# A change to a kernel

A Trainium2 kernel in Tile for eight cores. Each change is traced through the code before it is run; then its result is given, and at the end why.

## The inputs

From the reference program:

~~~python
kernel_name = 'mk_xattn_ffn_d1_seqx_r4_76f07a'
~~~

The reference program's inputs, by name, type and shape, before any split over the cores:

~~~text
x: bfloat16 [4, 1024, 256]
ctx_1024: bfloat16 [4, 77, 256]
L0_xattn_Wq: bfloat16 [256, 256]
L0_xattn_bq: bfloat16 [256]
L0_xattn_Wk: bfloat16 [256, 16]
L0_xattn_bk: bfloat16 [16]
L0_xattn_Wv: bfloat16 [256, 16]
L0_xattn_bv: bfloat16 [16]
L0_xattn_Wo: bfloat16 [256, 256]
L0_xattn_bo: bfloat16 [256]
L0_ffn_W1: bfloat16 [256, 1024]
L0_ffn_b1: bfloat16 [1024]
L0_ffn_W2: bfloat16 [1024, 256]
L0_ffn_b2: bfloat16 [256]
~~~

## The kernel

This version passes the check below.

~~~python
from contextlib import ExitStack
from concourse import mybir
from concourse.libnrt import PhysicalAddress, logical_to_physical_core_id, get_dma_mask_from_physical
BF = mybir.dt.bfloat16
F32 = mybir.dt.float32
AF = mybir.ActivationFunctionType
ALU = mybir.AluOpType
ET = mybir.EngineType
D, H, DK, S, NK = 256, 16, 16, 512, 77
GH = 8
CW, NCH = 128, 5
INTER = 1024
EPS = 1e-5
NT = 4
def input_shard_spec():
    return {"x": (("core_a", "core_b"), "hbm", None), "ctx_1024": (("core_a", "core_b"), None, None)}
def chunk_heads(c):
    lo, hi = c * CW, min((c + 1) * CW, GH * NK) - 1
    return lo // NK, hi // NK + 1
class Kernel:
    T0, P, FL = 5.9, 2.1, 0.6
    Q = ((2.0, 2.6, 3.4, 3.75, 4.1, 4.5, 5.1),
         (4.6, 5.2, 5.8, 6.1, 6.4, 6.8, 7.2),
         (6.0, 6.6, 7.1, 7.3, 7.5, 7.8, 8.3),
         (6.8, 7.5, 8.0, 9.2, 9.4, 9.7, 10.1))
    def __init__(self, tc, ins, out, st):
        self.tc, self.nc, self.ins, self.out = tc, tc.nc, ins, out
        self.const = st.enter_context(tc.sbuf_pool(name="const", bufs=1))
        self.work = st.enter_context(tc.sbuf_pool(name="work", bufs=4))
        self.ps_tp = st.enter_context(tc.psum_pool(name="ps_tp", bufs=2))
        self.ps_mm = st.enter_context(tc.psum_pool(name="ps_mm", bufs=2))
        self.ps_s = st.enter_context(tc.psum_pool(name="ps_s", bufs=3))
        self.ps_o = st.enter_context(tc.psum_pool(name="ps_o", bufs=1))
        self.events = []
    def at(self, time, fn, *args):
        self.events.append((time, len(self.events), fn, args))
    def emit(self):
        for _, _, fn, args in sorted(self.events, key=lambda e: e[:2]):
            fn(*args)
        self.events = []
    def setup(self):
        nc, ins, const = self.nc, self.ins, self.const
        nc.scalar.preload_act_table_set("natural_log_exp_and_others")
        warm = const.tile([128, 512], BF, name="warm")
        nc.vector.memset(warm[:], 0.0)
        ctx_sb = const.tile([128, D], BF, name="ctx_sb")
        nc.vector.memset(ctx_sb[64:128, :], 0.0)
        brow = const.tile([32, 128], BF, name="brow")
        nc.vector.memset(brow[:], 0.0)
        bqrow = const.tile([32, 128], BF, name="bqrow")
        nc.vector.memset(bqrow[:], 0.0)
        xv = ins["x"][0].rearrange("(p t) d -> p t d", t=NT)
        self.x = [const.tile([128, D], BF, name=f"x{t}") for t in range(NT)]
        wk = const.tile([128, 2, DK], BF, name="wk")
        wv = const.tile([128, 2, DK], BF, name="wv")
        self.wq = const.tile([128, 2, D], BF, name="wq")
        bkr = const.tile([1, GH, DK], BF, name="bkr")
        bv_bc = const.tile([128, DK], BF, name="bv_bc")
        bo_bc = const.tile([128, D], BF, name="bo_bc")
        self.wo = const.tile([128, 2, D], BF, name="wo")
        self.w1 = const.tile([128, 2, INTER], BF, name="w1")
        self.w2 = const.tile([128, 8, D], BF, name="w2")
        b2_bc = const.tile([128, D], BF, name="b2_bc")
        def cols(name):
            return ins[name].rearrange("(c p) n -> p c n", p=128)
        nc.sync.dma_start(out=self.x[0][:], in_=xv[:, 0, :])
        nc.sync.dma_start(out=ctx_sb[0:NK, :], in_=ins["ctx_1024"][0])
        nc.sync.dma_start(out=wk[:], in_=cols("L0_xattn_Wk"))
        nc.sync.dma_start(out=self.wq[:], in_=cols("L0_xattn_Wq"))
        nc.sync.dma_start(out=bqrow[0:2, :], in_=ins["L0_xattn_bq"].rearrange("(c p) -> c p", p=128))
        nc.sync.dma_start(out=self.x[1][:], in_=xv[:, 1, :])
        nc.sync.dma_start(out=wv[:], in_=cols("L0_xattn_Wv"))
        nc.sync.dma_start(out=bv_bc[:], in_=ins["L0_xattn_bv"][None, :].broadcast_to([128, DK]))
        nc.sync.dma_start(out=self.x[2][:], in_=xv[:, 2, :])
        nc.sync.dma_start(out=self.x[3][:], in_=xv[:, 3, :])
        nc.sync.dma_start(out=self.wo[:], in_=cols("L0_xattn_Wo"))
        nc.sync.dma_start(out=bo_bc[:], in_=ins["L0_xattn_bo"][None, :].broadcast_to([128, D]))
        nc.sync.dma_start(out=self.w1[:], in_=cols("L0_ffn_W1"))
        nc.sync.dma_start(out=self.w2[:], in_=cols("L0_ffn_W2"))
        nc.sync.dma_start(out=b2_bc[:], in_=ins["L0_ffn_b2"][None, :].broadcast_to([128, D]))
        ident = self.ident = const.tile([128, 128], BF, name="ident")
        nc.gpsimd.memset(ident[:], 1.0)
        nc.gpsimd.affine_select(out=ident[:], in_=ident[:], pattern=[[-1, 128]], compare_op=ALU.is_equal,
                                fill=0.0, base=0, channel_multiplier=1)
        self.eps = const.tile([128, 1], F32, name="eps")
        nc.gpsimd.memset(self.eps[:], EPS)
        nc.gpsimd.dma_start(out=bkr[:], in_=ins["L0_xattn_bk"][None, None, :].broadcast_to([1, GH, DK]))
        nc.gpsimd.dma_start(out=brow[0:8, :], in_=ins["L0_ffn_b1"].rearrange("(c p) -> c p", p=128))
        mask1 = const.tile([128, GH], BF, name="mask1")
        nc.gpsimd.memset(mask1[:], 1.0)
        nc.gpsimd.affine_select(out=mask1[:], in_=mask1[:], pattern=[[-16, GH]], compare_op=ALU.is_ge,
                                fill=0.0, base=0, channel_multiplier=1)
        nc.gpsimd.affine_select(out=mask1[:], in_=mask1[:], pattern=[[16, GH]], compare_op=ALU.is_ge,
                                fill=0.0, base=15, channel_multiplier=-1)
        ones = const.tile([1, 128], BF, name="ones")
        nc.gpsimd.memset(ones[:], 1.0)
        self.kbd = const.tile([128, NCH * CW], BF, name="kbd")
        nc.gpsimd.memset(self.kbd[:, GH * NK:], 0.0)
        vext = const.tile([128, NCH, DK + 1], BF, name="vext")
        nc.gpsimd.memset(vext[:, :, DK:DK + 1], 1.0)
        mask2 = const.tile([128, NCH, GH], BF, name="mask2")
        nc.gpsimd.memset(mask2[:], 1.0)
        nc.gpsimd.affine_select(out=mask2[:], in_=mask2[:], pattern=[[CW, NCH], [-NK, GH]], compare_op=ALU.is_ge,
                                fill=0.0, base=0, channel_multiplier=1)
        nc.gpsimd.affine_select(out=mask2[:], in_=mask2[:], pattern=[[-CW, NCH], [NK, GH]], compare_op=ALU.is_ge,
                                fill=0.0, base=NK - 1, channel_multiplier=-1)
        self.brow, self.bqrow, self.wk, self.wv, self.bkr, self.ones, self.mask1, self.mask2 = brow, bqrow, wk, wv, bkr, ones, mask1, mask2
        self.vext, self.bv_bc, self.bo_bc, self.b2_bc, self.ctx_sb, self.warm = vext, bv_bc, bo_bc, b2_bc, ctx_sb, warm
    def warmup(self, n, w=512):
        nc = self.nc
        for i in range(n):
            wps = self.ps_s.tile([128, 512], F32, name="wps", tag="s")
            nc.tensor.matmul(wps[:, 0:w], self.warm[:, 0:128], self.warm[:, 0:w], start=True, stop=True)
    def plan_setup(self):
        nc, const, at = self.nc, self.const, self.at
        wkr = const.tile([128, 2, GH, DK], BF, name="wkr")
        ctxT = const.tile([128, 2, 3, NK], BF, name="ctxT")
        ctxTf = ctxT[:].rearrange("p c r k -> p c (r k)")
        kbdv = self.kbd[:, 0:GH * NK].rearrange("p (h k) -> p h k", k=NK)
        bcol = self.bcol = const.tile([128, 32], F32, name="bcol")
        self.vbd = const.tile([128, NCH, GH, DK + 1], BF, name="vbd")
        self.xb = [const.tile([128, D], BF, name=f"xb{t}") for t in range(NT)]
        self.nb1 = const.tile([128, 4], F32, name="nb1")
        b1r = const.tile([128, 4, 128], BF, name="b1r")
        self.b2x = const.tile([128, D], F32, name="b2x")
        d = {}
        def ctx_tp():
            d["cps"] = self.ps_tp.tile([128, 2, 128], BF, name="cps", tag="tp")
            for c in range(2):
                nc.tensor.transpose(d["cps"][:, c, :], self.ctx_sb[:, c * 128:(c + 1) * 128], self.ident[:])
        def k_mm():
            kps = d["kps"] = self.ps_mm.tile([128, NK], F32, name="kps", tag="mm")
            for c in range(2):
                nc.tensor.matmul(kps[:], wkr[:, c].rearrange("p r d -> p (r d)"), ctxTf[:, c, 0:NK],
                                 start=(c == 0), stop=False)
            nc.tensor.matmul(kps[:], self.bkr[:].rearrange("a r d -> a (r d)"), self.ones[:, 0:NK], start=False, stop=True)
        def kbd_part(h0, h1):
            nc.vector.tensor_tensor(
                out=kbdv[:, h0:h1, :], in0=d["kps"][:].unsqueeze(1).broadcast_to([128, h1 - h0, NK]),
                in1=self.mask1[:, h0:h1].unsqueeze(2).broadcast_to([128, h1 - h0, NK]), op=ALU.mult)
        bqcol = self.bqcol = const.tile([128, 32], F32, name="bqcol")
        def brow_tp(src, name):
            d[name] = self.ps_tp.tile([128, 32], BF, name=name, tag="tp")
            nc.tensor.transpose(d[name][:], src[:], self.ident[0:32, 0:32])
        def v_mm():
            vps = d["vps"] = self.ps_mm.tile([128, NCH, DK], F32, name="vps", tag="mm")
            for ch in range(NCH):
                off = (ch * CW) % NK
                for c in range(2):
                    nc.tensor.matmul(vps[:, ch, :], ctxTf[:, c, off:off + CW], self.wv[:, c, :],
                                     start=(c == 0), stop=(c == 1))
        def v_ext():
            nc.vector.tensor_tensor(out=self.vext[:, :, 0:DK], in0=d["vps"][:],
                                    in1=self.bv_bc[:].unsqueeze(1).broadcast_to([128, NCH, DK]), op=ALU.add)
        def v_bd():
            nc.gpsimd.tensor_tensor(
                out=self.vbd[:], in0=self.vext[:].unsqueeze(2).broadcast_to([128, NCH, GH, DK + 1]),
                in1=self.mask2[:].unsqueeze(3).broadcast_to([128, NCH, GH, DK + 1]), op=ALU.mult)
        def xb(t):
            nc.gpsimd.tensor_tensor(out=self.xb[t][:], in0=self.x[t][:], in1=self.bo_bc[:], op=ALU.add)
        def b1_prep():
            nc.gpsimd.tensor_scalar(out=self.nb1[:], in0=bcol[:, 0:4], scalar1=-1.0, scalar2=None, op0=ALU.mult)
            nc.gpsimd.tensor_copy(b1r[:], bcol[:, 0:4].unsqueeze(2).broadcast_to([128, 4, 128]))
        def b2_mm():
            d["b2"] = self.ps_mm.tile([128, D], F32, name="b2ps", tag="mm")
            for m in range(4):
                nc.tensor.matmul(d["b2"][:], b1r[:, m, :], self.w2[:, m, :], start=(m == 0), stop=(m == 3))
        T0 = self.T0
        at(0.0, self.warmup, 5)
        at(2.95, self.warmup, 2, 256)
        at(3.8, self.warmup, 3, 256)
        at(4.6, self.warmup, 3, 256)
        at(5.2, self.warmup, 2, 256)
        at(2.5, lambda: nc.vector.tensor_copy(wkr[:], self.wk[:].unsqueeze(2).broadcast_to([128, 2, GH, DK])))
        at(2.9, ctx_tp)
        at(3.3, lambda: nc.scalar.copy(out=ctxT[:, :, 0], in_=d["cps"][:, :, 0:NK]))
        at(3.6, lambda: nc.gpsimd.tensor_copy(ctxT[:, :, 1:3], ctxT[:, :, 0:1].broadcast_to([128, 2, 2, NK])))
        at(3.6, k_mm)
        at(4.1, kbd_part, 0, 4)
        at(3.8, brow_tp, self.bqrow, "bqps")
        at(4.0, lambda: nc.vector.tensor_copy(bqcol[:], d["bqps"][:]))
        at(4.9, brow_tp, self.brow, "bps")
        at(4.45, kbd_part, 4, 8)
        at(5.45, lambda: nc.vector.tensor_copy(bcol[:], d["bps"][:]))
        at(5.05, v_mm)
        at(5.55, v_ext)
        at(5.7, v_bd)
        for t in range(NT):
            at(5.71 + .01 * t, xb, t)
        at(5.705, b1_prep)
        at(T0 + 4.0, b2_mm)
        at(T0 + 4.6, lambda: nc.vector.tensor_tensor(out=self.b2x[:], in0=d["b2"][:], in1=self.b2_bc[:], op=ALU.add))
    def plan_tile(self, t):
        nc, work, at = self.nc, self.work, self.at
        d = {}
        def ln(name, src, when):
            stats = work.tile([128, 6], F32, name=f"st_{name}", tag="st")
            mv = work.tile([128, 2], F32, name=f"mv_{name}", tag="mv")
            rstd = work.tile([128, 1], F32, name=f"rs_{name}", tag="rs")
            z = work.tile([128, D], BF, name=f"z_{name}", tag="z")
            def bn():
                nc.vector.bn_stats(out=stats[:], in_=src())
                nc.vector.bn_aggr(out=mv[:], in_=stats[:])
            def rs():
                nc.scalar.activation(out=rstd[:], in_=mv[:, 1:2], func=AF.Ln, bias=self.eps[:, 0:1], scale=1.0)
                nc.scalar.activation(out=rstd[:], in_=rstd[:], func=AF.Exp, scale=-0.5)
            def zz():
                nc.vector.tensor_scalar(out=z[:], in0=src(), scalar1=mv[:, 0:1], scalar2=rstd[:],
                                        op0=ALU.subtract, op1=ALU.mult)
            at(when[0], bn)
            at(when[1], rs)
            at(when[2], zz)
            return z
        def transposed(src, name, when):
            dst = work.tile([128, 2, 128], BF, name=f"t_{name}", tag=f"t{name[0]}")
            def tp():
                d[name] = self.ps_tp.tile([128, 2, 128], BF, name=f"tp_{name}", tag="tp")
                for c in range(2):
                    nc.tensor.transpose(d[name][:, c, :], src[:, c * 128:(c + 1) * 128], self.ident[:])
            at(when[0], tp)
            at(when[1], lambda: nc.scalar.copy(out=dst[:], in_=d[name][:]))
            return dst
        tau = self.T0 + self.P * t
        q0 = self.Q[t]
        z1 = ln(f"a{t}", lambda: self.x[t][:], q0[0:3])
        zt = transposed(z1, f"a{t}", q0[3:5])
        qt = work.tile([128, 2, 128], BF, name=f"qt{t}", tag="qt")
        pt = work.tile([128, 2 * NCH, 128], BF, name=f"pt{t}", tag="pt")
        on = work.tile([128, D], BF, name=f"on{t}", tag="on")
        y1 = work.tile([128, D], BF, name=f"y1_{t}", tag="y1")
        y1b = work.tile([128, D], F32, name=f"y1b{t}", tag="y1b")
        ht = work.tile([128, 8, 128], BF, name=f"ht{t}", tag="ht")
        def q_mm():
            d["q"] = self.ps_mm.tile([128, 2, 128], F32, name=f"qps{t}", tag="mm")
            for m in range(2):
                for c in range(2):
                    nc.tensor.matmul(d["q"][:, m, :], self.wq[:, c, m * 128:(m + 1) * 128], zt[:, c, :],
                                     start=(c == 0), stop=(c == 1))
        at(q0[5], q_mm)
        at(q0[6], lambda: nc.vector.tensor_tensor(
            out=qt[:], in0=d["q"][:], in1=self.bqcol[:, 0:2].unsqueeze(2).broadcast_to([128, 2, 128]), op=ALU.add))
        def s_mm(i0, n):
            d["s", i0] = self.ps_s.tile([128, 4, 128], F32, name=f"s{t}_{i0}", tag="s")
            for j in range(n):
                m, ch = divmod(i0 + j, NCH)
                nc.tensor.matmul(d["s", i0][:, j, :], self.kbd[:, ch * CW:(ch + 1) * CW], qt[:, m, :], start=True, stop=True)
        def s_exp(i0, n):
            nc.scalar.activation(out=pt[:, i0:i0 + n, :], in_=d["s", i0][:, 0:n, :], func=AF.Exp, scale=0.25)
        def pv(i0, n):
            if i0 == 0:
                d["o"] = self.ps_o.tile([128, H, DK + 1], F32, name=f"o{t}", tag="o")
            for i in range(i0, i0 + n):
                m, ch = divmod(i, NCH)
                h0, h1 = chunk_heads(ch)
                nc.tensor.matmul(d["o"][:, m * GH + h0:m * GH + h1, :], pt[:, i, :], self.vbd[:, ch, h0:h1, :],
                                 start=(i == 0), stop=(i == 2 * NCH - 1), skip_group_check=True)
        for (i0, n), a, b, c in zip(((0, 4), (4, 4), (8, 2)), (0, .3, .6), (.3, .8, 1.3), (1.0, 1.5, 1.8)):
            at(tau + a, s_mm, i0, n)
            at(tau + b, s_exp, i0, n)
            at(tau + c, pv, i0, n)
        def norm():
            r = self.r[:, t, :]
            nc.vector.reciprocal(out=r, in_=d["o"][:, :, DK])
            nc.vector.tensor_tensor(out=on[:].rearrange("p (h d) -> p h d", d=DK), in0=d["o"][:, :, 0:DK],
                                    in1=r.unsqueeze(2).broadcast_to([128, H, DK]), op=ALU.mult)
        at(tau + 2.1, norm)
        ot = transposed(on, f"o{t}", (tau + 2.8, tau + 3.0))
        def wo_mm():
            d["y"] = self.ps_mm.tile([128, D], F32, name=f"yps{t}", tag="mm")
            for c in range(2):
                nc.tensor.matmul(d["y"][:], ot[:, c, :], self.wo[:, c, :], start=(c == 0), stop=(c == 1))
        at(tau + 3.45, wo_mm)
        at(tau + 3.9, lambda: nc.vector.tensor_tensor(out=y1[:], in0=d["y"][:], in1=self.xb[t][:], op=ALU.add))
        at(tau + 4.9, lambda: nc.gpsimd.tensor_tensor(out=y1b[:], in0=y1[:], in1=self.b2x[:], op=ALU.add))
        z2 = ln(f"f{t}", lambda: y1[:], (tau + 4.3, tau + 4.9, tau + 5.4))
        z2t = transposed(z2, f"f{t}", (tau + 5.8, tau + 6.0))
        def f1_mm(m0):
            d["h", m0] = self.ps_s.tile([128, 4, 128], F32, name=f"h{t}_{m0}", tag="s")
            for j in range(4):
                m = m0 + j
                for c in range(2):
                    nc.tensor.matmul(d["h", m0][:, j, :], self.w1[:, c, m * 128:(m + 1) * 128], z2t[:, c, :],
                                     start=(c == 0), stop=(c == 1))
        def relu_act():
            for m in range(4, 8):
                nc.scalar.activation(out=ht[:, m, :], in_=d["h", 4][:, m - 4, :], func=AF.Relu,
                                     bias=self.bcol[:, m:m + 1], scale=1.0)
        def relu_dve():
            nc.vector.tensor_tensor(out=ht[:, 0:4, :], in0=d["h", 0][:],
                                    in1=self.nb1[:].unsqueeze(2).broadcast_to([128, 4, 128]), op=ALU.max)
        def f2_mm(m0):
            if m0 == 0:
                d["f"] = self.ps_mm.tile([128, D], F32, name=f"fps{t}", tag="mm")
            for m in range(m0, m0 + 4):
                nc.tensor.matmul(d["f"][:], ht[:, m, :], self.w2[:, m, :], start=(m == 0), stop=(m == 7))
        u = tau + 6.4 + self.FL * t
        at(u, f1_mm, 0)
        at(u + .6, f1_mm, 4)
        at(u + .8, relu_dve)
        at(u + 1.4, relu_act)
        at(u + 2.0, f2_mm, 0)
        at(u + 2.6, f2_mm, 4)
        at(u + 3.4, lambda: nc.vector.tensor_tensor(out=self.yo[t][:], in0=d["f"][:], in1=y1b[:], op=ALU.add))
    def run(self):
        tc, nc, const = self.tc, self.nc, self.const
        yo = self.yo = [const.tile([128, D], BF, name=f"yo{t}") for t in range(NT)]
        land = [const.tile([128, 8, D], BF, name=f"land{t}") for t in range(NT)]
        self.r = const.tile([128, NT, H], F32, name="r")
        with tc.manual_schedule():
            self.setup()
            self.plan_setup()
            for t in range(NT):
                self.plan_tile(t)
            self.emit()
        ov = self.out.rearrange("b (e p t) d -> t p (b e) d", e=2, t=NT)
        with tc.collective(replica_groups=[list(range(8))], shared_outs=[l[:] for l in land], sems=NT) as cc:
            for arm in tc.SwitchCoreId([ET.Pool, ET.SP], n=512):
                rank = arm.logical % 8
                base = arm.logical - rank
                dphys = logical_to_physical_core_id(base, arm.node_id_4, trn_type="TRN2")
                pa = PhysicalAddress.from_phys(dphys, node_id=arm.node_id_4)
                if rank == 0:
                    cc.wait_entry_barrier(synchronizes=[l[:] for l in land])
                    tot = 0
                    for r in range(1, 8):
                        ph = logical_to_physical_core_id(base + r, arm.node_id_4, trn_type="TRN2")
                        tot += bin(get_dma_mask_from_physical(ph, dphys)).count("1")
                    for t in range(NT):
                        nc.sync.dma_start(out=ov[t][:, 0, :], in_=yo[t][:])
                        cc.wait_inc(cc.sems[t], tot, acquire=[land[t][:]])
                        nc.sync.dma_start(out=ov[t][:, 1:8, :], in_=land[t][:, 1:8])
                else:
                    mask = get_dma_mask_from_physical(arm.pa.phys, dphys)
                    for t in range(NT):
                        cc.remote_dma(land[t][:, rank], yo[t][:], remote_sem=cc.sems[t], pid=pa.pnc,
                                      routing_id=pa.rid, dma_engine_mask=mask)
def kernel(tc, ins, outs):
    with ExitStack() as st:
        Kernel(tc, ins, outs[0], st).run()
~~~

## The check

Each version is built for the chip and then run in the instruction-level simulator with its race detector on. The run must end, and the outputs must be finite and agree with the reference within bounds. A version can fail by a data race, a semaphore race, a deadlock, NaN or inf, wrong values, a read of memory that it has not written, or a refusal by the build. The simulator fills memory that was never written with NaN and refuses most reads of bytes that still belong to an earlier tile. Tile gives a tile its slot at its first write; tiles of one tag take their slots in the order in which the code first writes them, while other ready work may be reordered; a deadlock over slots is found when the kernel is built.

## Change 1, to the kernel above

~~~diff
--- before.py
+++ after.py
@@ -11,6 +11,7 @@
 CW, NCH = 128, 5
 INTER = 1024
 EPS = 1e-5
+R_MIN, R_MAX = 1e-15, 1e15
 NT = 4
 def input_shard_spec():
     return {"x": (("core_a", "core_b"), "hbm", None), "ctx_1024": (("core_a", "core_b"), None, None)}
@@ -18,6 +19,7 @@
     lo, hi = c * CW, min((c + 1) * CW, GH * NK) - 1
     return lo // NK, hi // NK + 1
 class Kernel:
+    TG, LATE = 19.9, (3,)
     T0, P, FL = 5.9, 2.1, 0.6
     Q = ((2.0, 2.6, 3.4, 3.75, 4.1, 4.5, 5.1),
          (4.6, 5.2, 5.8, 6.1, 6.4, 6.8, 7.2),
@@ -92,6 +94,8 @@
                                 fill=0.0, base=0, channel_multiplier=1)
         nc.gpsimd.affine_select(out=mask1[:], in_=mask1[:], pattern=[[16, GH]], compare_op=ALU.is_ge,
                                 fill=0.0, base=15, channel_multiplier=-1)
+        self.ident_ones = const.tile([128, 1], BF, name="ones_col")
+        nc.gpsimd.memset(self.ident_ones[:], 1.0)
         ones = const.tile([1, 128], BF, name="ones")
         nc.gpsimd.memset(ones[:], 1.0)
         self.kbd = const.tile([128, NCH * CW], BF, name="kbd")
@@ -264,6 +268,7 @@
             nc.vector.tensor_tensor(out=on[:].rearrange("p (h d) -> p h d", d=DK), in0=d["o"][:, :, 0:DK],
                                     in1=r.unsqueeze(2).broadcast_to([128, H, DK]), op=ALU.mult)
         at(tau + 2.1, norm)
+        self.bits[t] = dict(qt=qt, pt=pt, y1b=y1b, z2t=None)
         ot = transposed(on, f"o{t}", (tau + 2.8, tau + 3.0))
         def wo_mm():
             d["y"] = self.ps_mm.tile([128, D], F32, name=f"yps{t}", tag="mm")
@@ -274,6 +279,7 @@
         at(tau + 4.9, lambda: nc.gpsimd.tensor_tensor(out=y1b[:], in0=y1[:], in1=self.b2x[:], op=ALU.add))
         z2 = ln(f"f{t}", lambda: y1[:], (tau + 4.3, tau + 4.9, tau + 5.4))
         z2t = transposed(z2, f"f{t}", (tau + 5.8, tau + 6.0))
+        self.bits[t]["z2t"] = z2t
         def f1_mm(m0):
             d["h", m0] = self.ps_s.tile([128, 4, 128], F32, name=f"h{t}_{m0}", tag="s")
             for j in range(4):
@@ -301,16 +307,145 @@
         at(u + 2.0, f2_mm, 0)
         at(u + 2.6, f2_mm, 4)
         at(u + 3.4, lambda: nc.vector.tensor_tensor(out=self.yo[t][:], in0=d["f"][:], in1=y1b[:], op=ALU.add))
+    def plan_guard(self):
+        nc, const, at = self.nc, self.const, self.at
+        n = NT * H
+        ok = const.tile([128, n], F32, name="ok")
+        cnt = const.tile([128, 1], F32, name="cnt")
+        cntb = const.tile([128, 1], BF, name="cntb")
+        self.total = const.tile([1, 1], mybir.dt.int32, name="total")
+        d = {}
+        def count():
+            r = self.r[:].rearrange("p t h -> p (t h)")
+            nc.vector.tensor_scalar(out=ok[:], in0=r, scalar1=R_MIN, scalar2=None, op0=ALU.is_ge)
+            nc.vector.scalar_tensor_tensor(out=ok[:], in0=r, scalar=R_MAX, in1=ok[:], op0=ALU.is_le, op1=ALU.mult,
+                                           accum_out=cnt[:])
+            nc.vector.tensor_copy(cntb[:], cnt[:])
+        def total():
+            d["n"] = self.ps_tp.tile([1, 2], F32, name="nps", tag="tp")
+            nc.tensor.matmul(d["n"][:, 0:1], cntb[:], self.ident_ones[:], start=True, stop=True)
+        def branch():
+            good = nc.values_load(self.total[0:1, 0:1], min_val=0, max_val=128 * n,
+                                  skip_runtime_bounds_check_because="a count of 128 * n flags")
+            with self.tc.If(good < 128 * n):
+                for t in range(NT):
+                    self.safe_tile(t)
+        T = self.T0 + 3 * self.P
+        at(T + 3.2, count)
+        at(T + 4.2, total)
+        at(T + 5.0, lambda: nc.vector.tensor_copy(self.total[:], d["n"][:, 0:1]))
+        at(self.TG, branch)
+    def ln_now(self, src, z, t):
+        nc, work = self.nc, self.work
+        stats = work.tile([128, 6], F32, name=f"gst{t}", tag="gst", bufs=1)
+        mv = work.tile([128, 2], F32, name=f"gmv{t}", tag="gmv", bufs=1)
+        rstd = work.tile([128, 1], F32, name=f"grs{t}", tag="grs", bufs=1)
+        nc.vector.bn_stats(out=stats[:], in_=src)
+        nc.vector.bn_aggr(out=mv[:], in_=stats[:])
+        nc.scalar.activation(out=rstd[:], in_=mv[:, 1:2], func=AF.Ln, bias=self.eps[:, 0:1], scale=1.0)
+        nc.scalar.activation(out=rstd[:], in_=rstd[:], func=AF.Exp, scale=-0.5)
+        nc.vector.tensor_scalar(out=z, in0=src, scalar1=mv[:, 0:1], scalar2=rstd[:], op0=ALU.subtract, op1=ALU.mult)
+    def tp_now(self, src, dst, name):
+        nc = self.nc
+        tp = self.ps_tp.tile([128, 2, 128], BF, name=name, tag="tp")
+        for c in range(2):
+            nc.tensor.transpose(tp[:, c, :], src[:, c * 128:(c + 1) * 128], self.ident[:])
+        nc.scalar.copy(out=dst, in_=tp[:])
+    def safe_tile(self, t):
+        nc, work = self.nc, self.work
+        last = t in self.LATE
+        def wt(shape, dt, name):
+            return work.tile(shape, dt, name=f"{name}{t}", tag=name, bufs=1)
+        z = wt([128, D], BF, "gz")
+        self.ln_now(self.x[t][:], z[:], f"a{t}")
+        zt = wt([128, 2, 128], BF, "gzt")
+        self.tp_now(z, zt[:], f"gtpa{t}")
+        qps = self.ps_mm.tile([128, 2, 128], F32, name=f"gq{t}", tag="mm")
+        for m in range(2):
+            for c in range(2):
+                nc.tensor.matmul(qps[:, m, :], self.wq[:, c, m * 128:(m + 1) * 128], zt[:, c, :],
+                                 start=(c == 0), stop=(c == 1))
+        qt = wt([128, 2, 128], BF, "gqt")
+        nc.vector.tensor_tensor(out=qt[:], in0=qps[:], in1=self.bqcol[:, 0:2].unsqueeze(2).broadcast_to([128, 2, 128]),
+                                op=ALU.add)
+        p = wt([128, 2, NCH * CW], BF, "gp")
+        nc.vector.memset(p[:, :, GH * NK:], 0.0)
+        sc = wt([128, 6, NK], F32, "gsc")
+        mx = wt([128, H], F32, "gmx")
+        for m in range(2):
+            for h0, h1 in ((0, 6), (6, GH)):
+                n = h1 - h0
+                sps = self.ps_s.tile([128, n, NK], F32, name=f"gs{t}_{m}{h0}", tag="s")
+                nc.tensor.matmul(sps[:].rearrange("p h k -> p (h k)"), qt[:, m, :], self.kbd[:, h0 * NK:h1 * NK],
+                                 start=True, stop=True)
+                mxs = mx[:, m * GH + h0:m * GH + h1]
+                nc.vector.tensor_reduce(out=mxs, in_=sps[:], op=ALU.max, axis=mybir.AxisListType.X)
+                nc.vector.tensor_tensor(out=sc[:, 0:n, :], in0=sps[:], in1=mxs.unsqueeze(2).broadcast_to([128, n, NK]),
+                                        op=ALU.subtract)
+                nc.scalar.activation(out=p[:, m, h0 * NK:h1 * NK], in_=sc[:, 0:n, :].rearrange("p h k -> p (h k)"),
+                                     func=AF.Exp, scale=0.25)
+        pt = wt([128, 2 * NCH, 128], BF, "gpt")
+        for i in range(2 * NCH):
+            m, ch = divmod(i, NCH)
+            tp = self.ps_tp.tile([128, 128], BF, name=f"gtp{t}_{i}", tag="tp")
+            nc.tensor.transpose(tp[:], p[:, m, ch * CW:(ch + 1) * CW], self.ident[:])
+            nc.scalar.copy(out=pt[:, i, :], in_=tp[:])
+        ops = self.ps_o.tile([128, H, DK + 1], F32, name=f"go{t}", tag="o")
+        for i in range(2 * NCH):
+            m, ch = divmod(i, NCH)
+            h0, h1 = chunk_heads(ch)
+            nc.tensor.matmul(ops[:, m * GH + h0:m * GH + h1, :], pt[:, i, :], self.vbd[:, ch, h0:h1, :],
+                             start=(i == 0), stop=(i == 2 * NCH - 1), skip_group_check=True)
+        r = wt([128, H], F32, "gr")
+        on = wt([128, D], BF, "gon")
+        nc.vector.reciprocal(out=r[:], in_=ops[:, :, DK])
+        nc.vector.tensor_tensor(out=on[:].rearrange("p (h d) -> p h d", d=DK), in0=ops[:, :, 0:DK],
+                                in1=r[:].unsqueeze(2).broadcast_to([128, H, DK]), op=ALU.mult)
+        ot = wt([128, 2, 128], BF, "got")
+        self.tp_now(on, ot[:], f"gtpo{t}")
+        yps = self.ps_mm.tile([128, D], F32, name=f"gy{t}", tag="mm")
+        for c in range(2):
+            nc.tensor.matmul(yps[:], ot[:, c, :], self.wo[:, c, :], start=(c == 0), stop=(c == 1))
+        y1 = wt([128, D], BF, "gy1")
+        nc.vector.tensor_tensor(out=y1[:], in0=yps[:], in1=self.xb[t][:], op=ALU.add)
+        y1b = self.bits[t]["y1b"] if last else wt([128, D], F32, "gy1b")
+        nc.vector.tensor_tensor(out=y1b[:], in0=y1[:], in1=self.b2x[:], op=ALU.add)
+        z2 = wt([128, D], BF, "gz2")
+        self.ln_now(y1[:], z2[:], f"f{t}")
+        z2t = self.bits[t]["z2t"] if last else wt([128, 2, 128], BF, "gz2t")
+        self.tp_now(z2, z2t[:], f"gtpf{t}")
+        if last:
+            return
+        ht = wt([128, 8, 128], BF, "ght")
+        for m0 in (0, 4):
+            hps = self.ps_s.tile([128, 4, 128], F32, name=f"gh{t}_{m0}", tag="s")
+            for m in range(m0, m0 + 4):
+                for c in range(2):
+                    nc.tensor.matmul(hps[:, m - m0, :], self.w1[:, c, m * 128:(m + 1) * 128], z2t[:, c, :],
+                                     start=(c == 0), stop=(c == 1))
+            if m0 == 0:
+                nc.vector.tensor_tensor(out=ht[:, 0:4, :], in0=hps[:],
+                                        in1=self.nb1[:].unsqueeze(2).broadcast_to([128, 4, 128]), op=ALU.max)
+            else:
+                for m in range(4, 8):
+                    nc.scalar.activation(out=ht[:, m, :], in_=hps[:, m - 4, :], func=AF.Relu,
+                                         bias=self.bcol[:, m:m + 1], scale=1.0)
+        fps = self.ps_mm.tile([128, D], F32, name=f"gf{t}", tag="mm")
+        for m in range(8):
+            nc.tensor.matmul(fps[:], ht[:, m, :], self.w2[:, m, :], start=(m == 0), stop=(m == 7))
+        nc.vector.tensor_tensor(out=self.yo[t][:], in0=fps[:], in1=y1b[:], op=ALU.add)
     def run(self):
         tc, nc, const = self.tc, self.nc, self.const
         yo = self.yo = [const.tile([128, D], BF, name=f"yo{t}") for t in range(NT)]
         land = [const.tile([128, 8, D], BF, name=f"land{t}") for t in range(NT)]
+        self.bits = {}
         self.r = const.tile([128, NT, H], F32, name="r")
         with tc.manual_schedule():
             self.setup()
             self.plan_setup()
             for t in range(NT):
                 self.plan_tile(t)
+            self.plan_guard()
             self.emit()
         ov = self.out.rearrange("b (e p t) d -> t p (b e) d", e=2, t=NT)
         with tc.collective(replica_groups=[list(range(8))], shared_outs=[l[:] for l in land], sems=NT) as cc:
~~~

### Trace

1. Hunks in order.
- Constants `R_MIN, R_MAX`, and class values `TG, LATE = 19.9, (3,)`.
- `setup`: new const column `ones_col` [128,1] BF, with a GpSimd memset.
- `plan_tile`: `self.bits[t]` holds qt, pt, y1b, and later z2t.
- `plan_guard`: const tiles `ok`, `cnt`, `cntb`, `total`; one PSUM tile `nps` of tag "tp"; an event that opens `tc.If`.
- `ln_now`, `tp_now`, `safe_tile`: new work tags with bufs=1, and PSUM tiles of tags "tp", "mm", "s", "o".
- `run`: `self.bits = {}` and `self.plan_guard()` before `emit`.

2. Are the names set in time? `self.bits = {}` precedes the loop over `plan_tile`. `self.bits[t] = dict(...)` precedes `self.bits[t]["z2t"] = z2t`. `self.r` is made before `plan_guard`. `nb1`, `bcol`, `b2x`, `xb`, `vbd` and `bqcol` are attributes from `plan_setup`. `self.x`, `kbd`, `wq`, `wo`, `w1`, `w2` come from `setup`. No name is missing.

3. Event times. T0=5.9 and P=2.1 give tau = 5.9, 8.0, 10.1, 12.2. `norm` runs at 8.0, 10.1, 12.2, 14.3. `count` is at 12.2+3.2=15.4, `total` at 16.4, the int copy at 17.2, and the branch at 19.9. All 4×16 columns of `r` are written by 14.3, so `count` reads no unwritten bytes.

4. Count arithmetic. `r` becomes [128,64]. `is_ge` writes 1.0 into `ok`. The second operation multiplies by `r <= 1e15` in place, same start and shape, with F32 `accum_out`. The accumulation is taken as a sum; its definition is not printed. Then cnt=64 per partition, exact in BF. The matmul of `cntb` [128,1] with `ident_ones` [128,1] gives a [1,1] F32 value of 8192, and the copy to int32 is exact. `128 * n` is 128·64=8192, so `good < 8192` is false when every flag holds. `nps` is [1,2], and only column 0 is written and read.

5. Do the drawn inputs take the branch? `d["o"][:, :, DK]` sums 77 exponentials of scaled scores. Layer-normalised inputs in ordinary ranges keep the sum far inside 1e-15 to 1e15. The earlier kernel passes with the same unshifted exponentials, so those sums are at least finite there. The reciprocal of an overflow would be 0 and would lower the count. The branch is therefore very likely not taken.

6. Operands. VectorE instructions with PSUM inputs take one each: `sps` with `mxs` in SBUF, `qps` with `bqcol`, `yps` with `xb`, `fps` with `y1b`. The `on` product reads PSUM `ops` and SBUF `r`. No GpSimd instruction touches PSUM. VectorE reads and writes of `cnt`, `ok` and `cntb` are in SBUF.

7. PSUM sizes. `sps` at n=6 is 6·77·4=1848 bytes; at n=2 it is 616. `go` is 16·17·4=1088. `gh` is 4·128·4=2048. The transposes are 256 or 512 bytes per partition. Each fits a 2 KiB bank, as the Trainium skill requires on its PSUM page. The banks stay at 2+2+3+1=8. SBUF growth is about 15 KiB, led by `gp` 2560, `gpt` 2560, `ght` 2048 and `gsc` 1848; the rest of the kernel is far from the limit.

8. Tag "tp" order near `nps`. tpo3 is written at 15.0 and copied at 15.2; tpf2 at 15.9 and 16.1; `nps` at 16.4 and 17.2; tpf3 at 18.0 and 18.2. At most one is live at a time, so two slots never block.

9. What straddles 19.9? Tile 2 has u=10.1+6.4+1.2=17.7: `f1_mm` at 17.7 and 18.3, `relu_dve` 18.5, `relu_act` 19.1, `f2_mm(0)` 19.7, `f2_mm(4)` 20.3, `yo[2]` at 21.1. Tile 3 has u=20.4, wholly after the branch; its `z2t` is written at 18.2 and `y1b` at 17.1. Tile 1 ends at 18.4. So `LATE` names tile 3 only, while tile 2 also finishes after the branch.

10. Values when taken: `safe_tile(2)` writes `self.yo[2]`, and at 21.1 the fast path writes it again from the unsafe `fps2`. Tile 2 would lose its repair. That is a real defect of the guarded path, but it is met only if the condition is true, which step 5 makes very unlikely.

11. Does the straddle deadlock on slots? `d["f"]` of tile 2 holds one of two "mm" slots from 19.7 to 21.1. Inside the block, "mm" tiles are first written in the order gq0, gy0, gf0, gq1, gy1, gf1, gq2, gy2, gf2, gq3, gy3: eleven. Each is read before the next is written: `gq` by the `qt` add, `gy` by the `y1` add, `gf` by the `yo` add. With slots taken from a free pool, gq0 takes the second slot and all the others follow in that slot. If slots alternated strictly, gy0 would need the slot of fps2, whose last reader lies beyond the block, and that is a cycle. The printed lines do not set the rotation; an allocator that hands out free slots closes the suspicion.

12. Other tags in the block. "s": tile 2's two tiles are read by 19.1, so three are free; the four `gs` per tile and the two `gh` of each of tiles 0 to 2 are read in turn. "o": o3 was last read at 14.3. "tp": each transpose is copied at once. The work tags at bufs=1 hold at most one tile in use: for instance `gp` of tile 1 follows the transposes of tile 0.

13. Not-taken path after the block. Does `f2_mm(4)` still accumulate onto `f2_mm(0)`? fps2 keeps its bank, and no block matmul is given that bank while the tile is live. `has_written` bits are cleared per bank and quadrant, so even a taken block leaves them.

14. Safe-path reads when taken: `p[:, :, 616:640]` is zeroed, `p[:, m, 0:462]` and `462:616` are written, so every transposed chunk is written. `sc[:, 0:n]` is written before it is read. Tile 3 overwrites `y1b` and `z2t`, then returns, and the fast FFN at 20.4 reads them. Tile tracks these as ordinary dependencies.

15. Race on the register load? `self.total` is written at 17.2 by VectorE and read by `values_load` at 19.9. Whether that load is tracked lies in unprinted code; Tile is responsible for semaphores. The collective begins after the schedule and reads `yo`, with its lines unchanged.

16. Weighing. The riskiest access is tile 2's fps held across the block, closed by the serial reads that let the free second "mm" slot serve all eleven tiles. Next comes a build deadlock if slots rotate strictly. The double write of `yo[2]` stays dormant on these inputs. The forecast is a pass, with a slot deadlock as the main alternative.

Verdict before the run: it passes the check (chance of passing: 66 in 100).

### Result

The version deadlocked.

~~~text
concourse.bass_interp.DeadlockException: Deadlock detected!
Tile gq0_711 (needed by I-696, BassTileConditionalBlock from kernel.py::330) is waiting for a slot of tag 'mm' of pool 'ps_mm' (bufs=2); only 1 of that tag's slots is held (by fps2_684), but this control-flow block can't start until as many are free as its body uses.
If the tiles on a line above must be live at the same time, raise bufs= for their tag or give some of them another tag.
Core 0, ins I-1265, InstMatmult from kernel.py::301 deadlocked waiting for instruction I-696, BassTileConditionalBlock from kernel.py::330 to start in instruction I-1265
Core 0, ins I-1266, InstMatmult from kernel.py::301 deadlocked waiting for instruction I-1265, InstMatmult from kernel.py::301 to start in instruction I-1266
Core 0, ins I-1267, InstMatmult from kernel.py::301 deadlocked waiting for instruction I-1266, InstMatmult from kernel.py::301 to start in instruction I-1267
Core 0, ins I-1270, InstMatmult from kernel.py::288 deadlocked waiting for instruction I-1264, InstTensorCopy from kernel.py::353 to complete in instruction I-1270
Core 0, ins I-1270, InstMatmult from kernel.py::288 deadlocked waiting for instruction I-1191, InstMatmult from kernel.py::379 to start in instruction I-1270
Core 0, ins I-1270, InstMatmult from kernel.py::288 deadlocked waiting for instruction I-1268, InstMatmult from kernel.py::301 to start in instruction I-1270
Core 0, ins I-1271, InstMatmult from kernel.py::288 deadlocked waiting for instruction I-1264, InstTensorCopy from kernel.py::353 to complete in instruction I-1271
Core 0, ins I-1271, InstMatmult from kernel.py::288 deadlocked waiting for instruction I-1270, InstMatmult from kernel.py::288 to start in instruction I-1271
Core 0, ins I-1271, InstMatmult from kernel.py::288 deadlocked waiting for instruction I-1191, InstMatmu
~~~

## Trying a fix

The message says that gq0_711, needed by conditional block I-696, waits for a slot of tag 'mm' (bufs=2): fps2_684 holds one, and the block cannot start until as many slots are free as its body uses. Tile 2 has u = 10.1 + 6.4 + 1.2 = 17.7, so `f2_mm` first writes fps2 at 19.7 and `yo[2]` reads it at 21.1. `TG` at 19.9 puts the block between them, while the remaining matmuls into fps2 wait for the block. The printed message is cut at its end. A repair must place the block where no 'mm' tile is live. That place must also follow the fast write of `yo[2]`, which would undo a safe result. Tile 3's FFN spans 20.4 to 23.8, so 24.0 clears every tag, and `LATE` must then be empty for `safe_tile(3)` to rewrite `yo[3]`.

~~~diff
--- before.py
+++ after.py
@@ -20,5 +20,5 @@
     return lo // NK, hi // NK + 1
 class Kernel:
-    TG, LATE = 19.9, (3,)
+    TG, LATE = 24.0, ()
     T0, P, FL = 5.9, 2.1, 0.6
     Q = ((2.0, 2.6, 3.4, 3.75, 4.1, 4.5, 5.1),
~~~

Tile 3 has u = 20.4, and its last event writes `yo[3]` at 23.8. At 24.0 every fast PSUM tile has had its last reader, so the block can get all slots of its tags. Work tags gain no new name, since tiles 0 to 2 already use `gy1b`, `gz2t` and `ght`. If taken, the block rewrites all four `yo` tiles before the collective reads them. What remains is a second fault hidden by the deadlock, in the count, the register load or the block itself. Chance of passing: 86 in 100.

The patched version passed the check.

The run confirms that with `TG` at 24.0 the slot cycle is gone; the patched version was not run on a chip. It cures the fault and also ends the overwrite of `yo[2]`. The block no longer precedes tile 3's FFN, so a taken block computes it again. "A repair must place the block where no 'mm' tile is live" is false: its `mm` tiles could take the one slot of tag `o` in turn with the `go` tiles, and that slot is free since 14.3. "That place must also follow the fast write of `yo[2]`" is too strong as well: a block at 19.5, before fps2 is written, could write tile 2's own `y1b` and `ht`, which the fast path reads only from 19.7 on. The block at 19.5 was not run.

## Why change 1 failed

The rule comes from the message: a control-flow block "can't start until as many are free as its body uses". The body writes eleven tiles of tag `mm`, and with bufs=2 that evidently counts as both slots, since one held slot is enough to stop it. Before the change no control-flow block stood in the hand-timed schedule, so a tile live across 19.9 held up no block there.

On a chip. The build stops while the instructions are being ordered, so no program exists and nothing reaches a chip.

The trace in hindsight. Step 11 found the right tile, pool and moment, then closed with "an allocator that hands out free slots closes the suspicion". It treated the block's eleven tiles as if they took slots one by one, so that one free slot would do. The block is scheduled as a single unit and needs its slots free before it starts. Strict rotation, the alternative step 11 offered, was not the mechanism either.

Step 13 assumed that the block starts, and step 16 repeated the closure.

The second fault, in step 10, is sound: a taken block's `yo[2]` would be overwritten by the later fast add. In the patched version the block follows all four fast writes of `yo`, so that overwrite is gone by the order of the code. By step 5 the drawn inputs very likely do not take that path, so the passing run is no proof of it.

To carry over. When a conditional block is placed inside a hand-timed schedule, list for each tag the tiles still live at that point and compare the free slots with what the whole body needs at its start. A live tile whose last use comes after the block cannot give its slot back before the block starts.
